# Coupling phase: one quarter of the twist product moved from the Vector engine to GpSimd, with its own semaphore

A Trainium2 kernel in raw Bass, reviewed for correctness before it was run.

## The reference

~~~python
import numpy as np
import jax
import jax.numpy as jnp
def _softmax(x, axis=-1):
    return jax.nn.softmax(x, axis=axis)
def _gelu(x):
    return jax.nn.gelu(x, approximate=True)
def _silu(x):
    return jax.nn.silu(x)
def _sigmoid(x):
    return jax.nn.sigmoid(x)
def _layernorm(x, axis=-1, eps=1e-05):
    m = jnp.mean(x, axis=axis, keepdims=True)
    v = jnp.var(x, axis=axis, keepdims=True)
    return (x - m) / jnp.sqrt(v + eps)
def _scatter_add(tgt, idx, src, axis=0):
    return tgt.at[idx].add(src)
def _segment_sum(src, seg, n):
    return jax.ops.segment_sum(src, seg, n)
kernel_name = 'mk_recurrent_d2_jaxref_r8_1caeed'
def setup_inputs(seed: int=0):
    np.random.seed(seed)
    _w = jnp.asarray
    def _L0_attn_setup():
        import jax, jax.numpy as jnp
        import numpy as np
        D_MODEL = 128
        NUM_HEADS = 16
        HEAD_DIM = D_MODEL // NUM_HEADS
        key = jax.random.key(seed)
        ks = jax.random.split(key, 7)
        B, T, C = (4, 256, D_MODEL)
        s = 1.0 / np.sqrt(C)
        return {'x': jax.random.normal(ks[0], (B, T, C), dtype=jnp.float32), 'ln_gamma': jnp.ones((C,), dtype=jnp.float32), 'ln_beta': jnp.zeros((C,), dtype=jnp.float32), 'w_qkv': jax.random.normal(ks[1], (C, 3 * C), dtype=jnp.float32) * s, 'b_qkv': jnp.zeros((3 * C,), dtype=jnp.float32), 'w_out': jax.random.normal(ks[2], (C, C), dtype=jnp.float32) * s, 'b_out': jnp.zeros((C,), dtype=jnp.float32)}
    _L0_attn_in = _L0_attn_setup()
    def _L0_ffn_setup():
        import jax, jax.numpy as jnp
        import numpy as np
        import math
        BETA = 0.9
        THRESHOLD = 1.0
        NUM_STEPS = 5
        ALPHA = 2.0
        @jax.custom_vjp
        def spike_fn(u):
            return (u > 0).astype(u.dtype)
        def _spike_fwd(u):
            return (spike_fn(u), u)
        def _spike_bwd(u, g):
            s = jnp.pi / 2.0 * ALPHA * u
            return (g * (ALPHA / 2.0) / (1.0 + s * s),)
        spike_fn.defvjp(_spike_fwd, _spike_bwd)
        key = jax.random.key(seed)
        k1, k2, k3 = jax.random.split(key, 3)
        n_embd = 128
        x = jax.random.normal(k1, (4, 256, n_embd), dtype=jnp.float32)
        W_fc = jax.random.normal(k2, (4 * n_embd, n_embd), dtype=jnp.float32) / math.sqrt(n_embd)
        W_proj = jax.random.normal(k3, (n_embd, 4 * n_embd), dtype=jnp.float32) / math.sqrt(4 * n_embd)
        return {'x': x, 'W_fc': W_fc, 'W_proj': W_proj}
    _L0_ffn_in = _L0_ffn_setup()
    def _L1_attn_setup():
        import math
        import jax, jax.numpy as jnp
        import numpy as np
        B, T, C, H = (1, 512, 128, 16)
        HD = C // H
        def get_slopes(n):
            def pow2(n):
                start = 2 ** (-2 ** (-(math.log2(n) - 3)))
                return [start * start ** i for i in range(n)]
            if math.log2(n).is_integer():
                return pow2(n)
            cp2 = 2 ** math.floor(math.log2(n))
            return pow2(cp2) + get_slopes(2 * cp2)[0::2][:n - cp2]
        key = jax.random.key(seed)
        ks = jax.random.split(key, 5)
        x = jax.random.normal(ks[0], (B, T, C), dtype=jnp.float32)
        mk = lambda k: 0.02 * jax.random.normal(k, (C, C), dtype=jnp.float32)
        return {'x': x, 'Wq': mk(ks[1]), 'bq': jnp.zeros((C,), jnp.float32), 'Wk': mk(ks[2]), 'bk': jnp.zeros((C,), jnp.float32), 'Wv': mk(ks[3]), 'bv': jnp.zeros((C,), jnp.float32), 'Wo': 0.02 / math.sqrt(24) * jax.random.normal(ks[4], (C, C), dtype=jnp.float32), 'bo': jnp.zeros((C,), jnp.float32)}
    _L1_attn_in = _L1_attn_setup()
    def _L1_ffn_setup():
        import jax, jax.numpy as jnp
        import numpy as np
        B, S, DIM = (4, 512, 128)
        BASE_COUPLING = 0.1
        NUM_CYCLES = 3
        def _gelu(x):
            return jax.nn.gelu(x, approximate=False)
        def _coupling_net(h, w1, b1, w2, b2, w3, b3, w4, b4):
            h = _gelu(h @ w1 + b1)
            h = _gelu(h @ w2 + b2)
            h = _gelu(h @ w3 + b3)
            return jax.nn.sigmoid(h @ w4 + b4)
        def _global_net(h, w1, b1, w2, b2, w3, b3):
            h = _gelu(h @ w1 + b1)
            h = _gelu(h @ w2 + b2)
            return jax.nn.sigmoid(h @ w3 + b3)
        def _twist(x):
            o_r, o_i, p_r, p_i = jnp.split(x, 4, axis=-1)
            return jnp.concatenate([p_r, -p_i, -o_r, o_i], axis=-1)
        key = jax.random.key(seed)
        ks = jax.random.split(key, 9)
        d = DIM
        def w(k, fan_in, fan_out):
            return jax.random.normal(k, (fan_in, fan_out), dtype=jnp.float32) / np.sqrt(fan_in).astype(np.float32)
        inp = {'x': jax.random.normal(ks[0], (B, S, d), dtype=jnp.float32)}
        cn_dims = [(d, d), (d, d // 2), (d // 2, d // 4), (d // 4, 1)]
        for i, (a, b) in enumerate(cn_dims):
            inp[f'cn_w{i + 1}'] = w(ks[1 + i], a, b)
            inp[f'cn_b{i + 1}'] = jnp.zeros((b,), dtype=jnp.float32)
        gc_dims = [(d, d // 2), (d // 2, d // 4), (d // 4, 1)]
        for i, (a, b) in enumerate(gc_dims):
            inp[f'gc_w{i + 1}'] = w(ks[5 + i], a, b)
            inp[f'gc_b{i + 1}'] = jnp.zeros((b,), dtype=jnp.float32)
        inp['adaptive_range'] = jnp.full((1,), 0.2, dtype=jnp.float32)
        return inp
    _L1_ffn_in = _L1_ffn_setup()
    _d = {'L0_attn_x': _L0_attn_in['x'], 'L0_attn_ln_gamma': _L0_attn_in['ln_gamma'], 'L0_attn_ln_beta': _L0_attn_in['ln_beta'], 'L0_attn_w_qkv': _L0_attn_in['w_qkv'], 'L0_attn_b_qkv': _L0_attn_in['b_qkv'], 'L0_attn_w_out': _L0_attn_in['w_out'], 'L0_attn_b_out': _L0_attn_in['b_out'], 'L0_ffn_W_fc': _L0_ffn_in['W_fc'], 'L0_ffn_W_proj': _L0_ffn_in['W_proj'], 'L1_attn_Wq': _L1_attn_in['Wq'], 'L1_attn_bq': _L1_attn_in['bq'], 'L1_attn_Wk': _L1_attn_in['Wk'], 'L1_attn_bk': _L1_attn_in['bk'], 'L1_attn_Wv': _L1_attn_in['Wv'], 'L1_attn_bv': _L1_attn_in['bv'], 'L1_attn_Wo': _L1_attn_in['Wo'], 'L1_attn_bo': _L1_attn_in['bo'], 'L1_ffn_cn_w1': _L1_ffn_in['cn_w1'], 'L1_ffn_cn_b1': _L1_ffn_in['cn_b1'], 'L1_ffn_cn_w2': _L1_ffn_in['cn_w2'], 'L1_ffn_cn_b2': _L1_ffn_in['cn_b2'], 'L1_ffn_cn_w3': _L1_ffn_in['cn_w3'], 'L1_ffn_cn_b3': _L1_ffn_in['cn_b3'], 'L1_ffn_cn_w4': _L1_ffn_in['cn_w4'], 'L1_ffn_cn_b4': _L1_ffn_in['cn_b4'], 'L1_ffn_gc_w1': _L1_ffn_in['gc_w1'], 'L1_ffn_gc_b1': _L1_ffn_in['gc_b1'], 'L1_ffn_gc_w2': _L1_ffn_in['gc_w2'], 'L1_ffn_gc_b2': _L1_ffn_in['gc_b2'], 'L1_ffn_gc_w3': _L1_ffn_in['gc_w3'], 'L1_ffn_gc_b3': _L1_ffn_in['gc_b3'], 'L1_ffn_adaptive_range': _L1_ffn_in['adaptive_range']}
    _x0 = _d['L0_attn_x']
    _d['L0_attn_x'] = jax.random.normal(jax.random.fold_in(jax.random.key(seed), 1), (4, 1024, 128), dtype=_x0.dtype)
    del _x0
    return _d
def reference(L0_attn_x, L0_attn_ln_gamma, L0_attn_ln_beta, L0_attn_w_qkv, L0_attn_b_qkv, L0_attn_w_out, L0_attn_b_out, L0_ffn_W_fc, L0_ffn_W_proj, L1_attn_Wq, L1_attn_bq, L1_attn_Wk, L1_attn_bk, L1_attn_Wv, L1_attn_bv, L1_attn_Wo, L1_attn_bo, L1_ffn_cn_w1, L1_ffn_cn_b1, L1_ffn_cn_w2, L1_ffn_cn_b2, L1_ffn_cn_w3, L1_ffn_cn_b3, L1_ffn_cn_w4, L1_ffn_cn_b4, L1_ffn_gc_w1, L1_ffn_gc_b1, L1_ffn_gc_w2, L1_ffn_gc_b2, L1_ffn_gc_w3, L1_ffn_gc_b3, L1_ffn_adaptive_range):
    def _L0_attn_ref(x, ln_gamma, ln_beta, w_qkv, b_qkv, w_out, b_out):
        import jax, jax.numpy as jnp
        import numpy as np
        D_MODEL = 128
        NUM_HEADS = 16
        HEAD_DIM = D_MODEL // NUM_HEADS
        B, T, C = x.shape
        residual = x
        mu = jnp.mean(x, axis=-1, keepdims=True)
        var = jnp.var(x, axis=-1, keepdims=True)
        h = (x - mu) * jax.lax.rsqrt(var + 1e-05) * ln_gamma + ln_beta
        qkv = (h @ w_qkv + b_qkv).reshape(B, T, 3, NUM_HEADS, HEAD_DIM)
        qkv = jnp.transpose(qkv, (2, 0, 3, 1, 4))
        q, k, v = (qkv[0], qkv[1], qkv[2])
        scores = jnp.einsum('bhqd,bhkd->bhqk', q, k) / np.sqrt(HEAD_DIM)
        attn = jax.nn.softmax(scores, axis=-1)
        out = jnp.einsum('bhqk,bhkd->bhqd', attn, v)
        out = jnp.transpose(out, (0, 2, 1, 3)).reshape(B, T, C)
        out = out @ w_out + b_out
        return residual + out
    def _L0_ffn_ref(x, W_fc, W_proj):
        import jax, jax.numpy as jnp
        import numpy as np
        import math
        BETA = 0.9
        THRESHOLD = 1.0
        NUM_STEPS = 5
        ALPHA = 2.0
        @jax.custom_vjp
        def spike_fn(u):
            return (u > 0).astype(u.dtype)
        def _spike_fwd(u):
            return (spike_fn(u), u)
        def _spike_bwd(u, g):
            s = jnp.pi / 2.0 * ALPHA * u
            return (g * (ALPHA / 2.0) / (1.0 + s * s),)
        spike_fn.defvjp(_spike_fwd, _spike_bwd)
        h = jnp.square(jax.nn.relu(jnp.einsum('bsd,fd->bsf', x, W_fc)))
        y = jnp.einsum('bsf,df->bsd', h, W_proj)
        def step(mem, _):
            reset = jax.lax.stop_gradient(spike_fn(mem - THRESHOLD))
            mem_new = BETA * mem + y - reset * THRESHOLD
            spk = spike_fn(mem_new - THRESHOLD)
            return (mem_new, spk)
        mem0 = jnp.zeros_like(y)
        _, spks = jax.lax.scan(step, mem0, None, length=NUM_STEPS)
        return jnp.sum(spks, axis=0) / NUM_STEPS
    def _L1_attn_ref(x, Wq, bq, Wk, bk, Wv, bv, Wo, bo):
        import math
        import jax, jax.numpy as jnp
        import numpy as np
        B, T, C, H = (1, 512, 128, 16)
        HD = C // H
        def get_slopes(n):
            def pow2(n):
                start = 2 ** (-2 ** (-(math.log2(n) - 3)))
                return [start * start ** i for i in range(n)]
            if math.log2(n).is_integer():
                return pow2(n)
            cp2 = 2 ** math.floor(math.log2(n))
            return pow2(cp2) + get_slopes(2 * cp2)[0::2][:n - cp2]
        b, t, c = x.shape
        proj = lambda W, bias: (x @ W + bias).reshape(b, t, H, HD).transpose(0, 2, 1, 3)
        q, k, v = (proj(Wq, bq), proj(Wk, bk), proj(Wv, bv))
        scale = 1.0 / jnp.sqrt(jnp.asarray(HD, x.dtype))
        attn = jnp.einsum('bhqd,bhkd->bhqk', q, k) * scale
        slopes = jnp.asarray(get_slopes(H), dtype=x.dtype)
        alibi = -slopes[:, None, None] * (t - 1 - jnp.arange(t, dtype=x.dtype))[None, None, :]
        attn = attn + alibi
        causal = jnp.tril(jnp.ones((t, t), dtype=bool))[None, None]
        attn = jnp.where(causal, attn, jnp.finfo(x.dtype).min)
        p = jax.nn.softmax(attn, axis=-1)
        out = jnp.einsum('bhqk,bhkd->bhqd', p, v).transpose(0, 2, 1, 3).reshape(b, t, c)
        return out @ Wo + bo
    def _L1_ffn_ref(x, cn_w1, cn_b1, cn_w2, cn_b2, cn_w3, cn_b3, cn_w4, cn_b4, gc_w1, gc_b1, gc_w2, gc_b2, gc_w3, gc_b3, adaptive_range):
        import jax, jax.numpy as jnp
        import numpy as np
        B, S, DIM = (4, 512, 128)
        BASE_COUPLING = 0.1
        NUM_CYCLES = 3
        def _gelu(x):
            return jax.nn.gelu(x, approximate=False)
        def _coupling_net(h, w1, b1, w2, b2, w3, b3, w4, b4):
            h = _gelu(h @ w1 + b1)
            h = _gelu(h @ w2 + b2)
            h = _gelu(h @ w3 + b3)
            return jax.nn.sigmoid(h @ w4 + b4)
        def _global_net(h, w1, b1, w2, b2, w3, b3):
            h = _gelu(h @ w1 + b1)
            h = _gelu(h @ w2 + b2)
            return jax.nn.sigmoid(h @ w3 + b3)
        def _twist(x):
            o_r, o_i, p_r, p_i = jnp.split(x, 4, axis=-1)
            return jnp.concatenate([p_r, -p_i, -o_r, o_i], axis=-1)
        global_context = x.mean(axis=1, keepdims=True)
        gf = _global_net(global_context, gc_w1, gc_b1, gc_w2, gc_b2, gc_w3, gc_b3)
        out = x
        for _ in range(NUM_CYCLES):
            tf = _coupling_net(out, cn_w1, cn_b1, cn_w2, cn_b2, cn_w3, cn_b3, cn_w4, cn_b4)
            combined = 0.7 * gf + 0.3 * tf
            coupling = BASE_COUPLING + adaptive_range * (combined - 0.5) * 2.0
            out = out + coupling * _twist(out)
        return out
    x = L0_attn_x
    xn = _layernorm(x, axis=-1)
    s = _L0_attn_ref(xn, L0_attn_ln_gamma, L0_attn_ln_beta, L0_attn_w_qkv, L0_attn_b_qkv, L0_attn_w_out, L0_attn_b_out)
    g = _silu(_L0_ffn_ref(xn, L0_ffn_W_fc, L0_ffn_W_proj))
    x = x + s * g
    xn = _layernorm(x, axis=-1)
    s = _L1_attn_ref(xn, L1_attn_Wq, L1_attn_bq, L1_attn_Wk, L1_attn_bk, L1_attn_Wv, L1_attn_bv, L1_attn_Wo, L1_attn_bo)
    g = _silu(_L1_ffn_ref(xn, L1_ffn_cn_w1, L1_ffn_cn_b1, L1_ffn_cn_w2, L1_ffn_cn_b2, L1_ffn_cn_w3, L1_ffn_cn_b3, L1_ffn_cn_w4, L1_ffn_cn_b4, L1_ffn_gc_w1, L1_ffn_gc_b1, L1_ffn_gc_w2, L1_ffn_gc_b2, L1_ffn_gc_w3, L1_ffn_gc_b3, L1_ffn_adaptive_range))
    x = x + s * g
    return x
_drawn_inputs = setup_inputs
def setup_inputs(seed=0):
    import zlib
    import numpy as np
    out = dict(_drawn_inputs(seed))
    spreads = {'L0_attn_ln_gamma': (1.0, 0.6),
     'L0_attn_ln_beta': (0.0, 0.291),
     'L0_attn_b_qkv': (0.0, 0.279),
     'L0_attn_b_out': (0.0, 0.296),
     'L1_attn_bq': (0.0, 0.8),
     'L1_attn_bk': (0.0, 2.0),
     'L1_attn_bv': (0.0, 0.8),
     'L1_attn_bo': (0.0, 0.1),
     'L1_ffn_cn_b1': (0.0, 2.0),
     'L1_ffn_cn_b2': (0.0, 2.0),
     'L1_ffn_cn_b3': (0.0, 2.0),
     'L1_ffn_gc_b1': (0.0, 0.8),
     'L1_ffn_gc_b2': (0.0, 0.8)}
    factors = {'L1_attn_Wq': 8.0,
     'L1_attn_Wk': 8.0,
     'L1_attn_Wv': 8.0,
     'L1_attn_Wo': 8.0,
     'L1_ffn_cn_w1': 8.0,
     'L1_ffn_cn_w2': 8.0,
     'L1_ffn_cn_w3': 8.0,
     'L1_ffn_cn_w4': 8.0,
     'L1_ffn_gc_w1': 8.0,
     'L1_ffn_gc_w2': 8.0,
     'L1_ffn_gc_w3': 64.0}
    for name, (base, spread) in spreads.items():
        noise = np.random.default_rng([zlib.crc32(name.encode()), seed]).standard_normal(out[name].shape)
        drawn = base * np.exp(spread * noise) if base else spread * noise
        out[name] = jnp.asarray(drawn.astype(out[name].dtype))
    for name, factor in factors.items():
        out[name] = (out[name] * factor).astype(out[name].dtype)
    return out
~~~

## The kernel before

This version passed the check below.

Parts that the change does not touch are left out, as marked.

~~~python
from contextlib import ExitStack
import numpy as np
import concourse.bass as bass
from concourse import mybir
F32 = mybir.dt.float32
BF16 = mybir.dt.bfloat16
I32 = mybir.dt.int32
ALU = mybir.AluOpType
ACT = mybir.ActivationFunctionType
AX = mybir.AxisListType
P = 128
B, T, C = 4, 1024, 128
H, D = 16, 8
N = B * T
NT = N // P
BT = T // P
HALF = 512
HT = HALF // P
G = 4
NG = H // G
FF = 512
FC = FF // P
SCALE = float(D) ** -0.5
EPS = 1e-5
RUNS = ((0, 3), (3, 2), (5, 1))
SPLIT_ROWS = D * 6
ROWS = 64
VW = 16
BOUND = 60.0
STEPS = 5
BETA = 0.9
MASK = -1.0e30
CYCLES = 3
ROOT_GUESS = 0x5F3759DF
H1, H2 = C // 2, C // 4
COUPLING_WEIGHTS = {
# ... lines 37 to 40 left out
COUPLING_LOADS = 19
class Semaphores:
    def __init__(self, nc, ctx, prefix):
        self.nc, self.ctx, self.prefix, self.all = nc, ctx, prefix, []
    def __call__(self, name):
        self.all.append(self.ctx.enter_context(self.nc.semaphore(f"{self.prefix}{name}")))
# ... lines 47 to 51 left out
    def wiped(self):
        ids = sorted(h.num for h in self.all)
        firsts = [n for n in ids if n - 1 not in ids]
        with self.nc.Block() as block:
            @block.sync
            def _(sp):
                for n in firsts:
                    end = next(m for m in range(n, n + len(ids) + 1) if m not in ids)
                    sp.sem_clear(range(n, end))
def reached(eng, sem, count):
    if not (isinstance(count, int) and count <= 0):
        eng.wait_ge(sem, count)
def after_first(eng, count, body):
    body(0)
    with eng.Fori(1, count) as i:
# ... lines 67 to 86 left out
def build(nc, a):
    x_t = a["L0_attn_x"].rearrange("b (t p) c -> p (b t) c", p=P)
    out_t = a["out"].rearrange("b (t p) c -> p (b t) c", p=P)
    q_rows = [nc.dram_tensor(f"q_rows{n}", [ROWS, H, N], BF16).ap() for n in range(2)]
    k_rows = [nc.dram_tensor(f"k_rows{n}", [ROWS, H, N], BF16).ap() for n in range(2)]
    with ExitStack() as ctx:
        def sb(name, shape, dt=F32):
            return ctx.enter_context(nc.sbuf_tensor(name, shape, dt))
# ... lines 95 to 111 left out
        for name in ("x_first", "x_rest", "cn_zeroed", "cn_in", "zeroed", "made", "stored00", "stored01", "stored10",
                     "stored11"):
            s[name] = ctx.enter_context(nc.semaphore(name))
# ... lines 115 to 121 left out
def constants_on_pool(nc, pool, s):
# ... lines 123 to 131 left out
    pool.wait_ge(zero, 2)
    for mask, sign in ((s["mask_kq"], 1), (s["mask_qk"], -1)):
        pool.affine_select(out=mask[:, :], in_=mask[:, :], compare_op=ALU.is_ge, fill=MASK, base=0,
                           pattern=[[sign, P]], channel_multiplier=-sign)
NEWTON = 3
MOMENT_STEPS = 5 + 3 * NEWTON
def moment_tiles(sb, n):
    return {"stats": sb("stats", [P, n, 6]), "moments": sb("moments", [P, n, 2]), "var": sb("var", [P, n]),
            "fix": sb("fix", [P, n]), "root": sb("root", [P, n])}
def token_moments(nc, dve, sources, work, rstd, sem, base):
    some = len(sources)
    stats, moments = work["stats"], work["moments"]
    v, f, r = (work[x][:, 0:some] for x in ("var", "fix", "root"))
    for n, (src, t) in enumerate(sources):
        nc.vector.bn_stats(stats[:, n, :], src(t)).then_inc(sem, 1)
    at = base + some
    dve.wait_ge(sem, at)
# ... lines 149 to 156 left out
    dve.wait_ge(sem, at + 4)
    nc.vector.tensor_scalar(r.bitcast(I32), r.bitcast(I32), -1, ROOT_GUESS, ALU.mult, ALU.add).then_inc(sem, 1)
    dve.wait_ge(sem, at + 5)
    for n in range(NEWTON):
        nc.vector.scalar_tensor_tensor(f, r, -0.5, r, ALU.mult, ALU.mult).then_inc(sem, 1)
        dve.wait_ge(sem, at + 5 + 3 * n + 1)
        nc.vector.tensor_tensor(f, f, v, ALU.mult).then_inc(sem, 1)
        dve.wait_ge(sem, at + 5 + 3 * n + 2)
        nc.vector.scalar_tensor_tensor(rstd if n == NEWTON - 1 else r, f, 1.5, r, ALU.add, ALU.mult).then_inc(sem, 1)
        dve.wait_ge(sem, at + 5 + 3 * n + 3)
def prepare(nc, a, s, layer, q_rows, k_rows, x_t):
    first = layer == 0
    with ExitStack() as ctx:
        def sb(name, shape, dt=F32):
            return ctx.enter_context(nc.sbuf_tensor(f"p{layer}_{name}", shape, dt))
        def ps(name, shape=(P, HALF)):
            return ctx.enter_context(nc.psum_tensor(f"p{layer}_{name}", list(shape), F32))
        sem = Semaphores(nc, ctx if first else s["ctx"], f"p{layer}_")
        KN = 32
# ... lines 176 to 225 left out
        def steps(body):
            def trip(b, own, late):
                for hf in range(2 if own else 1):
                    body(2 * b + hf, hf, BT * b + HT * hf, own, late or hf == 1)
            return trip
        with nc.Block() as block:
            @block.sync
            def _(sp):
# ... lines 234 to 245 left out
                if first:
                    sp.dma_start(bo_row[:, 0, :], a["L0_attn_b_out"].rearrange("(o c) -> o c", o=1)).then_inc(bo_in, 16)
                    sp.dma_start(bo_row[:, 1, :], a["L1_attn_bo"].rearrange("(o c) -> o c", o=1)).then_inc(bo_in, 16)
                    for b in range(1, B):
                        later = slice(b * BT, (b + 1) * BT)
                        sp.dma_start(s["x"][:, later, :], x_t[:, later, :]).then_inc(s["x_rest"], 16)
                    sp.dma_start(s["wo"][:, 0, :], a["L0_attn_w_out"]).then_inc(rows_in, 16)
                    sp.dma_start(s["wo"][:, 1, :], a["L1_attn_Wo"]).then_inc(rows_in, 16)
                for b in range(B):
                    tok = slice(b * T, (b + 1) * T)
                    sp.dma_start(q_rows[SPLIT_ROWS:ROWS, :, tok], a["q_extra"][layer].bitcast(BF16)).then_inc(rows_in, 16)
                    sp.dma_start(k_rows[SPLIT_ROWS:ROWS, :, tok], a["k_extra"][layer].bitcast(BF16)).then_inc(rows_in, 16)
# ... lines 258 to 260 left out
                def store(b):
                    for hf in range(2):
                        sp.wait_ge(parts_rdy, 2 * b + hf + 1)
                        tok = bass.ds(T * b + HALF * hf, HALF)
                        for part, (r, n) in enumerate(RUNS):
                            def blocks(rows):
                                return rows[D * r:D * r + D * n, :, tok].rearrange("(r d) h t -> (d h) r t", d=D)
                            same = parts[hf][:, 0, part:part + 1, :]
                            sp.dma_start(blocks(q_rows), same.broadcast_to([P, n, HALF])).then_inc(stored[hf], 16)
# ... lines 270 to 273 left out
            def _(pool):
# ... lines 275 to 284 left out
                def step(b):
                    for hf in range(2):
                        m, tiles = 2 * b + hf, bass.ds(BT * b + HT * hf, HT)
                        if first:
# ... lines 289 to 293 left out
                            for f in range(FC):
                                pool.wait_ge(relu_in, FC * m + f + 1)
                                pool.tensor_tensor(hidden[:, f, :], relu[:, f, :], relu[:, f, :], ALU.mult).then_inc(hid_rdy, 1)
                        else:
                            pool.wait_ge(xch_rdy, m + 1)
# ... lines 299 to 349 left out
            def _(dve):
# ... lines 351 to 360 left out
                def layernorm(norms_of, base):
                    sources = [(src, t) for src, _, _ in norms_of for t in range(HT)]
                    r = rstd[:, 0:len(sources)]
                    token_moments(nc, dve, sources, work, r, ln, base)
                    for n, (src, dst, rdy) in enumerate(norms_of):
                        for t in range(HT):
                            k = HT * n + t
                            ins = nc.vector.tensor_scalar(dst[:, t, :], src(t), work["moments"][:, k, 0:1], rstd[:, k:k + 1],
                                                          ALU.subtract, ALU.mult)
                        ins.then_inc(rdy, 1)
                def norm_of_x(tiles, hf):
                    return (lambda t: s["x"][:, bass.ds(tiles + t, 1), :].rearrange("p o c -> p (o c)"), xs[hf], xs_rdy)
                def norm_of_xs(hf):
                    return (lambda t: xs[hf][:, t, :], hs[hf], hs_rdy)
                if first:
                    dve.wait_ge(s["x_first"], 16)
                    layernorm([norm_of_x(0, 0)], 0)
                AHEAD = HT + MOMENT_STEPS
                A_STEP = 2 * HT + MOMENT_STEPS
                def step(m, hf, tiles, own, late):
# ... lines 381 to 392 left out
                    elif own:
                        reached(dve, mean_ps, m - 1)
                        for t in range(HT):
                            tile = bass.ds(tiles + t, 1)
                            ins = nc.vector.tensor_scalar(
                                xs[hf][:, t, :], s["x"][:, tile, :].rearrange("p o c -> p (o c)"), s["mean"][:, tile],
                                s["rstd"][:, tile], ALU.subtract, ALU.mult)
                        ins.then_inc(xs_rdy, 1)
                    if isinstance(m, int) and m == 0:
# ... lines 402 to 436 left out
                ch.after(nc.vector.tensor_copy(peak[:, :], tr_x[0:1, 0:2 * KN]))
                ch.after(nc.vector.tensor_tensor(peak[:, 0:H], peak[:, 0:H], peak[:, KN:KN + H], ALU.mult))
                ch.after(nc.vector.reduce_max(peak[:, H:H + 1], peak[:, 0:H], axis=AX.X))
                ch.after(nc.vector.tensor_scalar(s["flag"][:, :], peak[:, H:H + 1], BOUND * BOUND, None, ALU.is_gt))
# ... lines 441 to 531 left out
def row_maxima(nc, a, s, layer, q_rows, k_rows):
    causal = layer == 1
    with ExitStack() as ctx:
        def sb(name, shape, dt=F32):
            return ctx.enter_context(nc.sbuf_tensor(f"m{layer}_{name}", shape, dt))
        sem = Semaphores(nc, s["ctx"], f"m{layer}_")
        START = 1
        SLOTS = 4
        UNITS = BT * G
# ... lines 541 to 546 left out
        sc = [ctx.enter_context(nc.psum_tensor(f"m{layer}_sc{n}", [P, T], F32)) for n in range(SLOTS)]
        staged = [sem(f"staged{n}") for n in range(2)]
        used = [sem(f"used{n}") for n in range(2)]
        scored, base_in, split, turned, row_in, out = (sem(x) for x in (
            "scored", "base_in", "split", "turned", "row_in", "out"))
        reduced = [sem(f"reduced{n}") for n in range(SLOTS)]
        with nc.Block() as block:
# ... lines 554 to 571 left out
            def _(pe):
                with pe.If(pe.value_load(s["flag"][0:1, 0:1], min_val=0, max_val=1) > 0):
                    for n in range(2):
                        pe.sem_inc(used[n], START)
                    with pe.Fori(0, B) as b:
                        with pe.Fori(0, NG // 2) as gg:
                            trip = 2 * b + gg
                            for n in range(2):
                                pe.wait_ge(staged[n], 64 * trip + 64)
                                for u in range(UNITS):
# ... lines 582 to 585 left out
                                    pe.wait_ge(reduced[slot], START + per_trip * trip + (n * UNITS + u) // SLOTS)
                                    part = slice(64 * i, 64 * i + ROWS)
                                    for k0 in range(0, width, HALF):
                                        k1 = min(width, k0 + HALF)
# ... lines 590 to 601 left out
                    with pe.Fori(0, NT) as t:
                        pe.wait_ge(split, 6)
                        pe.wait_ge(row_in, START + t)
                        nc.tensor.transpose(sc[0][:, 0:P // 2].bitcast(BF16),
                                            parts[:, bass.ds(t, 1), :, :].rearrange("p o r h -> p (o r h)"),
                                            s["ident_bf"][:, :]).then_inc(turned, 1)
                with pe.Else():
                    pe.nop()
            @block.vector
            def _(dve):
                with dve.If(dve.value_load(s["flag"][0:1, 0:1], min_val=0, max_val=1) > 0):
# ... lines 613 to 630 left out
                    for b in range(B):
                        tiles = slice(b * BT, (b + 1) * BT)
                        ins = nc.vector.tensor_tensor(maxima[:, tiles, :], base[:, :, :], maxima[:, tiles, :], ALU.subtract)
                    ch.after(ins)
# ... lines 635 to 638 left out
                    with dve.Fori(0, NT) as t:
                        dve.wait_ge(turned, t + 1)
                        nc.vector.tensor_copy(rows[:, bass.ds(P * t, P)], sc[0][0:3 * H, 0:P // 2].bitcast(BF16)).then_inc(row_in, 1)
                with dve.Else():
                    dve.nop()
def attention(nc, a, s, layer, q_rows, k_rows, out_t):
    causal = layer == 1
    first = layer == 0
    LAG = 2 if first else 4
    WARM_UP = 6
# ... lines 649 to 651 left out
    L = len(groups)
    S = NG * L
    ends = [g * L + j for g in range(NG) for j in range(L) if groups[j][4]]
    ENDS = len(ends)
# ... lines 656 to 661 left out
    JOBS = len(jobs)
    norm_steps = [at + 3 for at, kind, _ in jobs if kind == "mix"] if first else []
    TAIL = max([jobs[-1][0]] + norm_steps) - S + 1
    GATE_ENDS = [ends[2], ends[4]]
    LINKS = ENDS + 4
    SPIKE_STEPS = 3 * (STEPS - 1) + 1
    def turn_index(k):
        return next(i for i, (_, kind, n) in enumerate(jobs) if (kind, n) == ("turn", k))
    def jobs_at(step):
        return [(index, kind, k) for index, (at, kind, k) in enumerate(jobs) if at == step]
    with ExitStack() as ctx:
        def sb(name, shape, dt=F32):
            return ctx.enter_context(nc.sbuf_tensor(f"a{layer}_{name}", shape, dt))
        sem = Semaphores(nc, s["ctx"], f"a{layer}_")
        SC, PR = 3, 2 * LAG
# ... lines 677 to 686 left out
        scores = [ctx.enter_context(nc.psum_tensor(f"a{layer}_sc{n}", [P, 2, HALF], F32)) for n in range(SC)]
        o_ps = ctx.enter_context(nc.psum_tensor(f"a{layer}_o", [P, HALF], F32))
        job_ps = ctx.enter_context(nc.psum_tensor(f"a{layer}_job", [P, HALF], F32))
        if first:
            mem = [sb(f"mem{n}", [P, 2, C]) for n in range(2)]
            count = sb("count", [P, 2, C])
            work = moment_tiles(sb, HT)
        gate_in, gate_scale = (s["y"], 1.0 / STEPS) if first else (s["xn"], 1.0)
# ... lines 695 to 701 left out
        spikes, exped, glink, gated = (sem(x) for x in ("spikes", "exped", "glink", "gated"))
        scaled, updated, moment = sem("scaled"), sem("updated"), sem("moment")
        stored = sem.pair("stored")
        UNITS = 2 * S
        def exp_count(unit, b):
            return len(range(unit % SC, UNITS, SC)) * b + unit // SC + 1
        def pv_count(group, b):
            return S // PR * b + group // PR + 1
        with nc.Block() as block:
            @block.sync
            def _(sp):
# ... lines 713 to 718 left out
                def trip(b, own, late):
# ... lines 720 to 722 left out
                    if late and not first:
                        for hf in range(2):
                            sp.wait_ge(updated, 2 * b - 1 + hf)
                            tiles = bass.ds(BT * b + HT * hf - BT, HT)
                            sp.dma_start(out_t[:, tiles, :], s["x"][:, tiles, :]).then_inc(stored[hf], 16)
# ... lines 728 to 735 left out
            def _(act):
                def trip(b, own, late):
                    if not own:
                        return
                    for j in range(S):
                        qh, kt, q0, _, _ = groups[j % L]
# ... lines 742 to 747 left out
                        if j in GATE_ENDS:
                            hf = GATE_ENDS.index(j)
                            if first:
                                act.wait_ge(spikes, NG * SPIKE_STEPS * b + NG // 2 * SPIKE_STEPS * (hf + 1))
                            reached(act, updated, 2 * b)
                            nc.scalar.activation(gate[:, HT * hf:HT * hf + HT, :], gate_in[:, bass.ds(BT * b + HT * hf, HT), :],
                                                 ACT.Exp, scale=-gate_scale).then_inc(exped, 1)
                trips(act, trip)
            @block.gpsimd
            def _(pool):
                def update(b, hf):
# ... lines 759 to 761 left out
                    pool.tensor_tensor(mix[hf][:, :, :], mix[hf][:, :, :], gate[:, HT * hf:HT * hf + HT, :],
                                       ALU.mult).then_inc(scaled, 1)
                    pool.wait_ge(scaled, 2 * b + hf + 1)
                    x = s["x"][:, bass.ds(BT * b + HT * hf, HT), :]
                    pool.tensor_tensor(x, x, mix[hf][:, :, :], ALU.add).then_inc(updated, 1)
                def trip(b, own, late):
                    if late:
# ... lines 769 to 773 left out
            def _(dve):
                nc.vector.memset(o_ps[:, :], 0.0).then_inc(o_clear, 1)
                def finish_gate(b, hf):
# ... lines 777 to 783 left out
                    nc.vector.scalar_tensor_tensor(part, gate_in[:, bass.ds(BT * b + HT * hf, HT), :], gate_scale, part,
                                                   ALU.mult, ALU.mult).then_inc(gated, 1)
                def step(b, at):
                    for k, end in enumerate(ends):
# ... lines 788 to 796 left out
                    for index, kind, k in jobs_at(at):
                        dve.wait_ge(job_rdy, JOBS * b + index + 1)
                        if kind == "turn":
# ... lines 800 to 803 left out
                            nc.vector.tensor_tensor(
                                tok[:, HT * qh:HT * qh + HT, G * D * g:G * D * g + G * D].rearrange("p t (h d) -> p t h d", d=D),
                                heads[:, :, :, 0:D],
                                recip[:, :, :].rearrange("p t (h o) -> p t h o", o=1).broadcast_to([P, HT, G, D]),
                                ALU.mult).then_inc(job_read, 1)
                            if first and k < NG:
                                spike(nc, dve, s["y"][:, bass.ds(BT * b + 2 * k, 2), :], mem, count, spikes,
                                      SPIKE_STEPS * (NG * b + k))
                        elif kind == "back":
                            nc.vector.tensor_copy(chan[:, :], job_ps[:, :]).then_inc(job_read, 1)
                        else:
                            reached(dve, updated, 2 * b + k - 1)
                            skip = (s["xn"][:, bass.ds(BT * b + HT * k, HT), :] if first
                                    else s["bo"][:, 1:2, :].broadcast_to([P, HT, C]))
                            nc.vector.tensor_tensor(mix[k][:, :, :], job_ps[:, :].rearrange("p (t c) -> p t c", c=C),
                                                    skip, ALU.add).then_inc(job_read, 1)
                    if at in norm_steps:
                        hf = norm_steps.index(at)
                        dve.wait_ge(updated, 2 * b + hf + 1)
                        tiles = BT * b + HT * hf
                        token_moments(nc, dve, [(lambda t: s["x"][:, bass.ds(tiles + t, 1), :].rearrange("p o c -> p (o c)"), t)
# ... lines 825 to 835 left out
            def _(pe):
# ... lines 837 to 840 left out
                def score(b, j):
# ... lines 842 to 846 left out
                    for pair in range(2):
# ... lines 848 to 850 left out
                        for i in range(2):
                            part = slice(64 * i, 64 * i + ROWS)
                            ins = nc.tensor.matmul(scores[slot][:, i, 0:HALF - q0], k_st[n][part, pair, kt * P:(kt + 1) * P],
                                                   q_st[n][part, pair, qh * HALF + q0:(qh + 1) * HALF],
# ... lines 855 to 871 left out
                def job(b, index, kind, k):
# ... lines 873 to 875 left out
                    for t in range(HT):
                        tile = slice(t * P, (t + 1) * P)
                        if kind == "turn":
                            ins = nc.tensor.transpose(job_ps[:, tile], o_sb[k % 2][:, tile], s["ident"][:, :])
# ... lines 880 to 898 left out
                trips(pe, trip)
def spike(nc, dve, y, mem, count, sem, base):
    ch = Chain(dve, sem, base)
    m0 = y
    ch.after(nc.vector.tensor_scalar(count[:, :, :], y, 1.0, None, ALU.is_gt))
    for step in range(1, STEPS):
        m1 = mem[step % 2]
        ch.after(nc.vector.scalar_tensor_tensor(m1[:, :, :], m0, BETA, y, ALU.mult, ALU.add))
        ch.after(nc.vector.scalar_tensor_tensor(m1[:, :, :], m0, 1.0, m1[:, :, :], ALU.is_gt, ALU.subtract, reverse1=True))
        last = step == STEPS - 1
        ch.after(nc.vector.scalar_tensor_tensor(y if last else count[:, :, :], m1[:, :, :], 1.0, count[:, :, :],
                                                ALU.is_gt, ALU.add))
        m0 = m1[:, :, :]
def load_coupling_weights(sp, a, s):
    cn = s["cn"]
    def column(name):
        return a[name].rearrange("(c o) -> c o", o=1)
    loads = [(cn["g1"][:, :], a["L1_ffn_gc_w1"]), (cn["g2"][:, :], a["L1_ffn_gc_w2"]),
             (cn["g3"][:, :], a["L1_ffn_gc_w3"]), (cn["gb1"][:, :], column("L1_ffn_gc_b1")),
             (cn["gb2"][:, :], column("L1_ffn_gc_b2")), (cn["scalars"][:, 0:1], column("L1_ffn_cn_b4")),
             (cn["scalars"][:, 1:2], column("L1_ffn_gc_b3")), (cn["scalars"][:, 2:3], column("L1_ffn_adaptive_range")),
             (cn["w1"][:, :], a["L1_ffn_cn_w1"]), (cn["w2"][:, :], a["L1_ffn_cn_w2"]), (cn["b1"][:, :], column("L1_ffn_cn_b1"))]
    for hf in range(2):
        wide, narrow = slice(H1 * hf, H1 * hf + H1), slice(H2 * hf, H2 * hf + H2)
        loads += [(cn["w3"][wide, narrow], a["L1_ffn_cn_w3"]), (cn["w4"][narrow, hf:hf + 1], a["L1_ffn_cn_w4"]),
                  (cn["b2"][wide, :], column("L1_ffn_cn_b2")), (cn["b3"][narrow, :], column("L1_ffn_cn_b3"))]
    assert len(loads) == COUPLING_LOADS
    for dst, src in loads:
        sp.dma_start(dst, src).then_inc(s["cn_in"], 16)
def coupling(nc, a, s):
    with ExitStack() as ctx:
        def sb(name, shape, dt=F32):
            return ctx.enter_context(nc.sbuf_tensor(f"n_{name}", shape, dt))
        sem = Semaphores(nc, s["ctx"], f"n_")
        Q = P // 4
        w1, w2, w3, w4, b1, b2, b3, g1, g2, g3, gb1, gb2, scalars = (s["cn"][name] for name in (
            "w1", "w2", "w3", "w4", "b1", "b2", "b3", "g1", "g2", "g3", "gb1", "gb2", "scalars"))
        w4_all, g3_all = sb("w4_all", [2 * H2, 2, P]), sb("g3_all", [H2, P])
        ones = sb("ones", [1, P])
        col = sb("col", [P, 8])
        mean = sb("mean", [P, B])
        u1, u2 = sb("gu1", [H1, B]), sb("gu2", [H2, B])
        gf = sb("gf", [P, B])
        offset = sb("offset", [P, B])
        h1 = [[sb(f"h1_{z}{hf}", [C, HALF]) for hf in range(2)] for z in range(2)]
        h2 = [sb(f"h2_{z}", [2 * H1, HALF]) for z in range(2)]
        h3 = [sb(f"h3_{z}", [2 * H2, HALF]) for z in range(2)]
        th = [[sb(f"th{z}{hf}", [P, HALF]) for hf in range(2)] for z in range(2)]
        change = [[sb(f"change{z}{hf}", [P, HALF]) for hf in range(2)] for z in range(2)]
        ps = [[ctx.enter_context(nc.psum_tensor(f"n_ps{z}_{k}", [P, HALF], F32)) for k in range(4)] for z in range(2)]
        const, gps, gact, chain, gready = (sem(x) for x in ("const", "gps", "gact", "chain", "gready"))
        layered, squashed = sem("layered"), sem("squashed")
        coupled, twisted, updated = sem.pair("coupled"), sem("twisted"), sem("updated")
        turned, kept = sem("turned"), sem("kept")
        xt = s["y"][:, :, :].rearrange("p t c -> p (t c)")
        LAYERED, TWISTED = 12, 4
        PAIRS = B // 2
        def layer_index(layer, z, hf=0):
            return {1: 2 * z + hf, 2: 4 + z, 3: 6 + z, 4: 8 + 2 * z + hf}[layer]
        def layer_count(c, pair, index):
            return LAYERED * PAIRS * c + LAYERED * pair + index + 1
        def twist_count(c, pair, z, hf):
            return TWISTED * PAIRS * c + TWISTED * pair + 2 * z + hf + 1
        def state(pair, z, hf):
            at = (2 * pair + z) * T + HALF * hf
            return xt[:, at:at + HALF]
        with nc.Block() as block:
            @block.gpsimd
            def _(pool):
                def cycle(c):
                    for pair in range(PAIRS):
                        for z in range(2):
                            for hf in range(2):
                                pool.wait_ge(twisted, twist_count(c, pair, z, hf))
                                out = state(pair, z, hf)
                                pool.tensor_tensor(out, out, change[z][hf][:, :], ALU.add).then_inc(updated, 1)
                after_first(pool, CYCLES, cycle)
            @block.scalar
            def _(act):
                act.wait_ge(gps, 1)
                nc.scalar.activation(u1[:, :], ps[0][0][0:H1, 0:B], ACT.Gelu, bias=gb1[:, :]).then_inc(gact, 1)
                act.wait_ge(gps, 2)
                nc.scalar.activation(u2[:, :], ps[0][1][0:H2, 0:B], ACT.Gelu, bias=gb2[:, :]).then_inc(gact, 1)
                act.wait_ge(gps, 3)
                act.wait_ge(gready, 1)
                nc.scalar.activation(gf[:, :], ps[0][2][:, 0:B], ACT.Tanh, bias=col[:, 1:2], scale=0.5).then_inc(gact, 1)
                def cycle(c):
                    for pair in range(PAIRS):
                        for z in range(2):
                            for hf in range(2):
                                act.wait_ge(layered, layer_count(c, pair, layer_index(1, z, hf)))
                                nc.scalar.activation(h1[z][hf][:, :], ps[z][hf][:, :], ACT.Gelu, bias=b1[:, :]).then_inc(squashed, 1)
                        for z in range(2):
                            act.wait_ge(layered, layer_count(c, pair, layer_index(2, z)))
                            nc.scalar.activation(h2[z][:, :], ps[z][2][:, :], ACT.Gelu, bias=b2[:, :]).then_inc(squashed, 1)
                        for z in range(2):
                            act.wait_ge(layered, layer_count(c, pair, layer_index(3, z)))
                            nc.scalar.activation(h3[z][:, :], ps[z][3][0:2 * H2, :], ACT.Gelu, bias=b3[:, :]).then_inc(squashed, 1)
                        for z in range(2):
                            for hf in range(2):
                                act.wait_ge(layered, layer_count(c, pair, layer_index(4, z, hf)))
                                reached(act, twisted, twist_count(c, pair, z, hf) - TWISTED)
                                nc.scalar.activation(th[z][hf][:, :], ps[z][hf][:, :], ACT.Tanh, bias=col[:, 0:1],
                                                     scale=0.5).then_inc(squashed, 1)
                            for hf in range(2):
                                if z == 0:
                                    act.wait_ge(squashed, layer_count(c, pair, layer_index(4, z, hf)))
                                    act.wait_ge(gready, 2)
                                    nc.scalar.activation(th[z][hf][:, :], th[z][hf][:, :], ACT.Identity,
                                                         bias=offset[:, 2 * pair:2 * pair + 1],
                                                         scale=col[:, 5:6]).then_inc(coupled[0], 1)
                after_first(act, CYCLES, cycle)
                for k in range(2 * B):
                    act.wait_ge(turned, k + 1)
                    nc.scalar.copy(s["xn"][:, HT * k:HT * k + HT, :],
                                   ps[k % 2][k // 2 % 2][:, :].rearrange("p (t c) -> p t c", c=C)).then_inc(kept, 1)
            @block.vector
            def _(dve):
                ch = Chain(dve, chain)
                nc.vector.memset(ones[:, :], 1.0).then_inc(const, 1)
                ch.after(nc.vector.reduce_sum(mean[:, :], s["xn_sums"][:, :].rearrange("p (b t) -> p b t", b=B), axis=AX.X))
                ch.mark(nc.vector.tensor_scalar_mul(mean[:, :], mean[:, :], 1.0 / T))
                dve.wait_ge(s["cn_in"], 16 * COUPLING_LOADS)
                for hf in range(2):
                    ch.mark(nc.vector.tensor_copy(w4_all[:, hf, :], w4[:, hf:hf + 1].broadcast_to([2 * H2, P])))
                nc.vector.tensor_copy(g3_all[:, :], g3[:, :].broadcast_to([H2, P])).then_inc(const, 1)
                dve.wait_ge(gps, 3)
                ch.after(nc.vector.tensor_copy(col[:, 2:5], ps[0][3][:, 0:3]))
                ch.mark(nc.vector.tensor_scalar_mul(col[:, 0:2], col[:, 2:4], 0.5))
                ch.mark(nc.vector.tensor_scalar_mul(col[:, 5:6], col[:, 4:5], 0.3))
                nc.vector.tensor_scalar_mul(col[:, 6:7], col[:, 4:5], 2.0).then_inc(gready, 1)
                dve.wait_ge(gready, 1)
                ch.wait()
                dve.wait_ge(gact, 3)
                ch.after(nc.vector.tensor_scalar(offset[:, :], gf[:, :], 0.35, col[:, 6:7], ALU.mult, ALU.mult))
                nc.vector.tensor_scalar_add(offset[:, :], offset[:, :], 0.1).then_inc(gready, 1)
                dve.wait_ge(gready, 2)
                def cycle(c):
                    for pair in range(PAIRS):
                        for z in range(2):
                            for hf in range(2):
                                t, count = th[z][hf], twist_count(c, pair, z, hf)
                                if z == 1:
                                    dve.wait_ge(squashed, layer_count(c, pair, layer_index(4, z, hf)))
                                    nc.vector.tensor_scalar(t[:, :], t[:, :], col[:, 5:6], offset[:, 2 * pair + 1:2 * pair + 2],
                                                            ALU.mult, ALU.add).then_inc(coupled[1], 1)
                                dve.wait_ge(coupled[z], 2 * PAIRS * c + 2 * pair + hf + 1)
                                reached(dve, updated, count - TWISTED)
                                for dst, src, sign in ((0, 2, 1.0), (1, 3, -1.0), (2, 0, -1.0), (3, 1, 1.0)):
                                    r = slice(Q * src, Q * src + Q)
                                    ins = nc.vector.scalar_tensor_tensor(
                                        change[z][hf][Q * dst:Q * dst + Q, :], state(pair, z, hf)[r, :], sign, t[r, :],
                                        ALU.mult, ALU.mult)
                                ins.then_inc(twisted, 1)
                after_first(dve, CYCLES, cycle)
            @block.tensor
            def _(pe):
                pe.wait_ge(const, 2)
                pe.wait_ge(chain, 4)
                nc.tensor.matmul(ps[0][0][0:H1, 0:B], g1[:, :], mean[:, :], start=True, stop=True).then_inc(gps, 1)
                nc.tensor.matmul(ps[0][3][:, 0:3], ones[:, :], scalars[:, 0:3], start=True, stop=True)
                pe.wait_ge(gact, 1)
                nc.tensor.matmul(ps[0][1][0:H2, 0:B], g2[:, :], u1[:, :], start=True, stop=True).then_inc(gps, 1)
                pe.wait_ge(gact, 2)
                nc.tensor.matmul(ps[0][2][:, 0:B], g3_all[:, :], u2[:, :], start=True, stop=True).then_inc(gps, 1)
                pe.wait_ge(gact, 3)
                pe.wait_ge(gready, 1)
                def cycle(c):
                    for pair in range(PAIRS):
                        for z in range(2):
                            for hf in range(2):
                                reached(pe, squashed, layer_count(c, pair, layer_index(4, z, hf)) - LAYERED)
                                reached(pe, updated, twist_count(c, pair, z, hf) - TWISTED * PAIRS)
                                nc.tensor.matmul(ps[z][hf][:, :], w1[:, :], state(pair, z, hf), start=True, stop=True).then_inc(layered, 1)
                        for z in range(2):
                            pe.wait_ge(squashed, layer_count(c, pair, layer_index(1, z, 1)))
                            for hf in range(2):
                                ins = nc.tensor.matmul(ps[z][2][H1 * hf:H1 * hf + H1, :], w2[:, :], h1[z][hf][:, :],
                                                       start=True, stop=True, tile_position=(0, H1 * hf))
                            ins.then_inc(layered, 1)
                        for z in range(2):
                            pe.wait_ge(squashed, layer_count(c, pair, layer_index(2, z)))
                            nc.tensor.matmul(ps[z][3][0:2 * H2, :], w3[:, :], h2[z][:, :], start=True, stop=True).then_inc(layered, 1)
                        for z in range(2):
                            pe.wait_ge(squashed, layer_count(c, pair, layer_index(3, z)))
                            for hf in range(2):
                                nc.tensor.matmul(ps[z][hf][:, :], w4_all[:, hf, :], h3[z][:, :], start=True, stop=True).then_inc(layered, 1)
                after_first(pe, CYCLES, cycle)
                for k in range(2 * B):
                    if k >= 4:
                        pe.wait_ge(kept, k - 3)
                    else:
                        pe.wait_ge(updated, TWISTED * PAIRS * CYCLES - 4 + 2 * (k % 2) + k // 2 + 1)
                    pe.wait_ge(updated, TWISTED * PAIRS * (CYCLES - 1) + k + 1)
                    for t in range(HT):
                        ins = nc.tensor.transpose(ps[k % 2][k // 2 % 2][:, t * P:(t + 1) * P],
                                                  s["y"][:, HT * k + t, :], s["ident"][:, :])
                    ins.then_inc(turned, 1)
_INS = ["L0_attn_x", "L0_attn_ln_gamma", "L0_attn_ln_beta", "L0_attn_w_qkv", "L0_attn_b_qkv", "L0_attn_w_out",
        "L0_attn_b_out", "L0_ffn_W_fc", "L0_ffn_W_proj", "L1_attn_Wq", "L1_attn_bq", "L1_attn_Wk", "L1_attn_bk",
# ... lines 1099 to 1101 left out
def position_rows():
# ... lines 1103 to 1113 left out
    base[1] = shift.reshape(H, BT, P).transpose(2, 1, 0)
    return {"q_extra": q, "k_extra": k, "q_shift": base}
def kernel(**inputs):
    import concourse.bacc as _bacc
# ... lines 1118 to 1120 left out
    for name, value in [(n, inputs[n]) for n in _INS] + list(position_rows().items()):
        x = np.ascontiguousarray(value)
        arrays[f"in_{name}_dram"] = x
        args[name] = nc.dram_tensor(f"in_{name}_dram", x.shape, mybir.dt.from_np(x.dtype), kind="ExternalInput").ap()
    args["out"] = nc.dram_tensor("out_0_dram", (B, T, C), F32, kind="ExternalOutput").ap()
    build(nc, args)
    r = _run(nc, [arrays], core_ids=[0])
    return r.results[0]["out_0_dram"]
~~~

## The change

In each coupling cycle the Vector engine formed all four partition-quarters of `change` before GpSimd added them to the state. The change gives GpSimd a quarter that needs no sign flip (destination rows 0 to 31 from source rows 64 to 95), so the Vector engine issues three products per half instead of four. A new semaphore `quarter` counts the GpSimd products. It orders each product before the GpSimd add that reads it, and before ScalarE overwrites the coupling tile `th`.

~~~diff
--- before.py
+++ after.py
@@ -948,9 +948,9 @@
         ps = [[ctx.enter_context(nc.psum_tensor(f"n_ps{z}_{k}", [P, HALF], F32)) for k in range(4)] for z in range(2)]
         const, gps, gact, chain, gready = (sem(x) for x in ("const", "gps", "gact", "chain", "gready"))
         layered, squashed = sem("layered"), sem("squashed")
         coupled, twisted, updated = sem.pair("coupled"), sem("twisted"), sem("updated")
-        turned, kept = sem("turned"), sem("kept")
+        turned, kept, quarter = sem("turned"), sem("kept"), sem("quarter")
         xt = s["y"][:, :, :].rearrange("p t c -> p (t c)")
         LAYERED, TWISTED = 12, 4
         PAIRS = B // 2
         def layer_index(layer, z, hf=0):
@@ -958,8 +958,10 @@
         def layer_count(c, pair, index):
             return LAYERED * PAIRS * c + LAYERED * pair + index + 1
         def twist_count(c, pair, z, hf):
             return TWISTED * PAIRS * c + TWISTED * pair + 2 * z + hf + 1
+        def coupled_count(c, pair, hf):
+            return 2 * PAIRS * c + 2 * pair + hf + 1
         def state(pair, z, hf):
             at = (2 * pair + z) * T + HALF * hf
             return xt[:, at:at + HALF]
         with nc.Block() as block:
@@ -968,10 +970,15 @@
                 def cycle(c):
                     for pair in range(PAIRS):
                         for z in range(2):
                             for hf in range(2):
-                                pool.wait_ge(twisted, twist_count(c, pair, z, hf))
-                                out = state(pair, z, hf)
+                                t, out, count = th[z][hf], state(pair, z, hf), twist_count(c, pair, z, hf)
+                                r = slice(2 * Q, 3 * Q)
+                                pool.wait_ge(coupled[z], coupled_count(c, pair, hf))
+                                reached(pool, updated, count - 1)
+                                pool.tensor_tensor(change[z][hf][0:Q, :], out[r, :], t[r, :], ALU.mult).then_inc(quarter, 1)
+                                pool.wait_ge(quarter, count)
+                                pool.wait_ge(twisted, count)
                                 pool.tensor_tensor(out, out, change[z][hf][:, :], ALU.add).then_inc(updated, 1)
                 after_first(pool, CYCLES, cycle)
             @block.scalar
             def _(act):
@@ -997,8 +1004,9 @@
                         for z in range(2):
                             for hf in range(2):
                                 act.wait_ge(layered, layer_count(c, pair, layer_index(4, z, hf)))
                                 reached(act, twisted, twist_count(c, pair, z, hf) - TWISTED)
+                                reached(act, quarter, twist_count(c, pair, z, hf) - TWISTED)
                                 nc.scalar.activation(th[z][hf][:, :], ps[z][hf][:, :], ACT.Tanh, bias=col[:, 0:1],
                                                      scale=0.5).then_inc(squashed, 1)
                             for hf in range(2):
                                 if z == 0:
@@ -1041,11 +1049,11 @@
                                 if z == 1:
                                     dve.wait_ge(squashed, layer_count(c, pair, layer_index(4, z, hf)))
                                     nc.vector.tensor_scalar(t[:, :], t[:, :], col[:, 5:6], offset[:, 2 * pair + 1:2 * pair + 2],
                                                             ALU.mult, ALU.add).then_inc(coupled[1], 1)
-                                dve.wait_ge(coupled[z], 2 * PAIRS * c + 2 * pair + hf + 1)
+                                dve.wait_ge(coupled[z], coupled_count(c, pair, hf))
                                 reached(dve, updated, count - TWISTED)
-                                for dst, src, sign in ((0, 2, 1.0), (1, 3, -1.0), (2, 0, -1.0), (3, 1, 1.0)):
+                                for dst, src, sign in ((1, 3, -1.0), (2, 0, -1.0), (3, 1, 1.0)):
                                     r = slice(Q * src, Q * src + Q)
                                     ins = nc.vector.scalar_tensor_tensor(
                                         change[z][hf][Q * dst:Q * dst + Q, :], state(pair, z, hf)[r, :], sign, t[r, :],
                                         ALU.mult, ALU.mult)
~~~

## The check

The check is the build for the chip, then a run in the instruction-level simulator with its race detector on. The run must end, and the outputs must be finite and agree with the reference within bounds. The ways it can end:

A. it passes
B. a data race: two accesses to the same memory (SBUF, PSUM or DRAM) that nothing orders, a PSUM bank conflict among them
C. a semaphore race: a wait that different increments can meet, or an increment or clear that is not ordered with a wait and can change what the wait sees
D. deadlock or hang: instructions wait on each other for ever, whether the build finds the cycle, the simulator stops, or the run times out
E. NaN or inf turns up in an output or on the way
F. wrong values: finite, but they differ from the reference by more than the check allows
G. a read of memory that was never written or still holds another tile's data, or an access out of bounds
H. the build refuses the kernel: no space, an operand or instruction that the hardware rules do not allow, or a check of the builder such as low-precision accumulation
I. the chip stops the program with an error

## The review, before the run

**Counts.** `quarter` rises once per (pair, z, hf) in the order of `twist_count`: 8 per cycle, 24 in all. It therefore has the same index as `twisted` and `updated`. Only GpSimd increments it, so no foreign increment can meet a wait. `coupled_count` is the old expression `2 * PAIRS * c + 2 * pair + hf + 1`. ScalarE raises `coupled[0]` four times a cycle and the Vector engine raises `coupled[1]` four times a cycle, so GpSimd as a second waiter sees values 1 to 4, 5 to 8 and 9 to 12.

**`th[z][hf]`, new reader GpSimd.**
- The read follows `pool.wait_ge(coupled[z], coupled_count(c, pair, hf))`. For z = 0 that is after ScalarE's Identity, for z = 1 after the Vector engine's in-place `tensor_scalar`.
- The next writer is ScalarE's Tanh for the same z, hf one pair later. It now has `reached(act, quarter, twist_count(c, pair, z, hf) - TWISTED)`, which is exactly the previous use. At c = 1, pair 0, z 0, hf 0 it waits for 9 - 4 = 5, which is pair 1, z 0, hf 0 of cycle 0.
- Identity and the Vector engine's in-place write come after that Tanh through `squashed`, so they inherit the order.

**`change[z][hf]`.**
- GpSimd writes rows 0:32 and the Vector engine rows 32:128, so the two writers are disjoint.
- GpSimd's earlier add read the tile at count - 4. `reached(pool, updated, count - 1)` covers that, and the Vector engine keeps `updated, count - TWISTED`.
- Before the add, `quarter >= count` orders the GpSimd rows and `twisted >= count` the other three quarters. `twisted` still hangs on the last Vector product, tuple `(3, 1, 1.0)`.
- The Trainium skill's GPSIMD Engine Reference says consecutive Pool instructions are no barrier between Q7 cores. The product reads partitions 64:96 and writes 0:32, so the self-waits on `quarter` and `updated` are needed. Both are present.

**State (`s["y"]`).** GpSimd reads rows 64:96 that it last wrote 8 counts earlier, and `updated >= count - 1` covers this. The add overwrites the state only after its own product and the Vector products have finished. Layer-1 matmul reads precede `coupled` through the layer chain. In cycle 0 the state comes from an earlier block, as it already did for TensorE and the Vector engine.

**Deadlock.** For index n, the product needs `coupled` for n and update n - 1. Add n needs product n and twist n. Twist n needs update n - 4. The next Tanh needs product n - 4 and twist n - 4. Every edge points to earlier work. The first product skips its wait because count - 1 = 0, and `reached` drops an integer that is not positive. Inside `Fori` the value is an expression of at least 8.

**Values.** Twist destination 0 is `p_r`, source 2 with sign +1, so a plain `ALU.mult` gives the same product. The removed tuple is `(0, 2, 1.0)`, and the other three stay. The coupling tile has the same value on every partition, because `w4_all` and `offset` are broadcast over them.

**Shapes and operands.** Both inputs are [32, 512] fp32 in SBUF starting at partition 64, and the output starts at 0. No PSUM operand reaches GpSimd. All four quarters of `change` are still written before the full-tile add. No tensor was added, so SBUF and PSUM use is unchanged.

**Least trusted.** The GpSimd `tensor_tensor` whose output starts at a different partition than its inputs deserves the least trust. The shown code has this shift only on the Vector engine, so a builder rule for GpSimd could refuse it. The warning about reading partitions that another core wrote suggests that such shifts are expected. A smaller doubt is one more semaphore held in `s["ctx"]` until the end, with part of the allocation hidden. The core has 256, of which some are reserved, and the shown lists look below that.

Chances: A 88%, B 3%, C 1%, D 1%, E 0.5%, F 1.5%, G 0.5%, H 4%, I 0.5%.

Forecast: A

## The result

The version passed the check.

## An earlier try

An earlier version of this change failed with a data race:

~~~text
RaceCondition: Serialization hazard (Pool instruction with Q7 core 4 reading SBUF partitions 64-79 then Pool instruction with Q7 core 0 reading SBUF partitions 64-79): the earlier instruction is Pool instruction #96 and engine Pool is only synchronized with Pool instructions through #95 when the current instruction issues; two Q7 cores both reading, or both writing, the same 16 SBUF partitions at the same time can corrupt data and hang the Pool engine (seen on trn2 hardware). Make the Pool engine wait for the earlier instruction's completion before it issues the current one.
Earlier instruction:
I-7024 :  PL TensorTensor wait:S[n_twisted]>=1 out=[dt.float32@y_set:[[4096, 128], [1, 512]]] in=[dt.float32@y_set:[[4096, 128], [1, 512]], dt.float32@n_change00_set:[[512, 128], [1, 512]]] op=AluOpType.add  update:S[n_updated]++1
Current instruction:
I-7026 :  PL TensorTensor wait:S[n_coupled0]>=2 out=[dt.float32@n_change01_set:[[512, 32], [1, 512]]] in=[dt.float32@y_set+262656:[[4096, 32], [1, 512]], dt.float32@n_th01_set+32768:[[512, 32], [1, 512]]] op=AluOpType.mult  update:S[n_quarter]++1
~~~

From that version to this one:

~~~diff
--- before.py
+++ after.py
@@ -968,19 +968,19 @@
             @block.gpsimd
             def _(pool):
                 def cycle(c):
                     for pair in range(PAIRS):
                         for z in range(2):
                             for hf in range(2):
                                 t, out, count = th[z][hf], state(pair, z, hf), twist_count(c, pair, z, hf)
                                 r = slice(2 * Q, 3 * Q)
                                 pool.wait_ge(coupled[z], coupled_count(c, pair, hf))
-                                reached(pool, updated, count - TWISTED)
+                                reached(pool, updated, count - 1)
                                 pool.tensor_tensor(change[z][hf][0:Q, :], out[r, :], t[r, :], ALU.mult).then_inc(quarter, 1)
                                 pool.wait_ge(quarter, count)
                                 pool.wait_ge(twisted, count)
                                 pool.tensor_tensor(out, out, change[z][hf][:, :], ALU.add).then_inc(updated, 1)
                 after_first(pool, CYCLES, cycle)
             @block.scalar
             def _(act):
                 act.wait_ge(gps, 1)
                 nc.scalar.activation(u1[:, :], ps[0][0][0:H1, 0:B], ACT.Gelu, bias=gb1[:, :]).then_inc(gact, 1)
~~~

## Which parts matter

Each of these was run through the same check:

- the change without its part at lines 972 to 973 (from `pool.wait_ge(twisted, twist_count(c, pair, z, hf))`) of the kernel before: read memory that it had not written, or went out of bounds ("RuntimeError: Attempt to read data for sbuf tensor n_change00 (id: 149) accessed memory that's potentially conflicting with /   - p1_rest (line 171, ")
- the change without its part at lines 1045 to 1047 (from `dve.wait_ge(coupled[z], 2 * PAIRS * c + 2 * pair + hf + 1)`) of the kernel before: failed with a data race ("RaceCondition: Single-core race (core 0) / WRITE(n_change00) without proper synchronization with prior op WRITE(n_change00) which is DVE instruction #965, but this WRITE is only synchronized with DVE instructions through #964. / Prior Instruction I-7416 : DVE TensorScalarPtr wait:S[n_coupled0]>=1 out=[dt.float32@n_change00_set:[[512, 32], [1, 512]]] in=[dt.float32@y_set+262144:[[4096, 32], [1, 512]], 1, dt.float32@n_th00_set+32768:[[512, 32], [1, 512]]] op0=AluOpType.mult reverse0=False op1=AluOpType.mult reverse1=False apply_transpose=False is_tensor_sc")

## Why

The change holds because each GpSimd product is fenced on both sides against GpSimd's own adds, and because its rows and its coupling tile have one writer at a time.

**GpSimd against itself.** This is the tightest place, and the earlier try decides it. That version had `reached(pool, updated, count - TWISTED)` before the product.

For c = 0, pair 0, z = 0, hf = 1, `count` is 2, so the argument is -2 and `reached` drops the wait. The tool's two instructions match that point. The earlier one is the add waiting for `S[n_twisted]>=1`, which is count 1. The current one is the product waiting for `S[n_coupled0]>=2`, with output `n_change01_set`.

The bytes of `y` do not overlap, because the product reads at `y_set+262656`, which is partition 64 plus the 512-element column offset of the second half. The complaint is about which cores read which partitions, not about bytes. In the add, Q7 core 4 reads partitions 64-79. In the product, core 0 reads the same partitions. The tool says two cores reading the same 16 partitions at once can corrupt data and hang the engine.

The present line `reached(pool, updated, count - 1)` makes product n wait for add n - 1. At count 2 it waits for 1. At count 9, the first of cycle 1, it waits for 8, the last add of cycle 0. Only count 1 skips the wait, and no earlier add of this loop exists there.

In the other direction, `pool.wait_ge(quarter, count)` holds add n behind product n. That covers the same overlap of cores and the add's read of `change` rows 0:32. Dropping this wait was not run.

**`change` rows 0:32.** Exactly one engine must write them.
- With the Pool part left out, nobody wrote them. The check stopped on a read of `n_change00` that it said conflicted with `p1_rest`.
- With the Vector part left out of the change, the old four tuples stayed and both engines wrote the rows. The check reported a WRITE/WRITE race on `n_change00`, with the prior Vector instruction reading `y_set+262144`, that is, partition 64. The printed text is cut before the second writer. The code makes it the GpSimd product.

**`th[z][hf]`.** GpSimd reads it after `pool.wait_ge(coupled[z], coupled_count(c, pair, hf))`. ScalarE overwrites it one pair later, behind `reached(act, quarter, twist_count(c, pair, z, hf) - TWISTED)`. The `twisted` wait does not imply this, because the Vector products can finish before the GpSimd product does. TensorE's layer 1 waits on `updated` only eight counts back, so it does not close the gap either. Leaving out this wait was not run. By the code, the Tanh could then overwrite `th` while GpSimd still reads it.

**The state.** Add n writes rows that product n reads, and `quarter` orders the two. The Vector reads are closed by `pool.wait_ge(twisted, count)`.

**Values.** The removed tuple was `(0, 2, 1.0)`, so the product without a sign factor is the same number.

At count 2 any smaller value, such as `count - 2`, is also not positive, so `reached` would drop the wait and leave the same two instructions unordered. The evidence does not settle whether the change is faster. It also does not show which instruction the tool would name if the ScalarE wait were missing.

## On a chip

The simulator pass does not show how much time the move saves on a chip. The SBUF page of the Trainium skill says a Vector instruction with two SBUF inputs and a GpSimd instruction that reads SBUF lock each other out, and both engines' products here have that form. The partition-sharing hazard of the earlier try is reported by the tool as seen on trn2 hardware, so the `count - 1` wait matters there too; no chip run is shown.

## The review in hindsight

The forecast was right. The deciding steps were the count of `quarter` against ScalarE's new wait and the finding that GpSimd's self-waits "are needed. Both are present."

There is one real flaw. The review justified the value `count - 1` by older data dependences: "GpSimd's earlier add read the tile at count - 4" for `change`, and "last wrote 8 counts earlier" for the state. Both reasons would equally have accepted `count - TWISTED`, which failed. Its general sentence on Q7 cores came close, but it was about reading what another core wrote, and the review did not work out which value that demands.

The reported hazard is two reads of one partition group by different cores. The code showed it: input rows 64:96, directly after a full-partition add in which core 4 reads partitions 64-79.

The place it trusted least, the partition shift on GpSimd, was accepted by the build. The inputs' start at partition 64 was nevertheless part of the cause of the earlier try's race, since core 0 then reads partitions 64-79; the other part was a wait that did not reach the add just before.

## What to carry to other kernels

When a GpSimd instruction has an operand that starts at a partition other than 0, check it against every GpSimd instruction that may still be running beside it, before and after, by partition group and not only by bytes. Two Q7 cores reading the same 16 partitions is reported as a hazard even when the columns differ, so the wait must reach the latest earlier GpSimd instruction that overlaps in this way; here that was the one immediately before. When part of a tile moves to another engine, remove the old writer and add the new one together. Here either half alone failed.
